# A change to a kernel

A Trainium2 kernel in raw Bass. Each change is traced through the code before it is run; then its result is given, and at the end why.

## The inputs

The reference program's inputs, by name, type and shape:

~~~text
x: float32 [8, 256, 512]
ctx_2048: float32 [8, 256, 512]
L0_xattn_gamma: float32 []
L0_ffn_gate_up_packed: int32 [2816, 64]
L0_ffn_gate_up_scales: float16 [4, 2816]
L0_ffn_down_packed: int32 [512, 176]
L0_ffn_down_scales: float16 [11, 512]
L1_xattn_Wq: float32 [512, 512]
L1_xattn_bq: float32 [512]
L1_xattn_Wkv: float32 [512, 1024]
L1_xattn_bkv: float32 [1024]
L1_xattn_Wp: float32 [512, 512]
L1_xattn_bp: float32 [512]
L1_ffn_w1: float32 [2048, 512]
L1_ffn_b1: float32 [2048]
L1_ffn_w2: float32 [512, 2048]
L1_ffn_b2: float32 [512]
~~~

## The kernel

This version passes the check below. Parts that the changes do not touch are left out, as marked.

~~~python
from collections import namedtuple
from contextlib import ExitStack
import concourse.bass as bass
from concourse import mybir
F32 = mybir.dt.float32
F16 = mybir.dt.float16
BF16 = mybir.dt.bfloat16
I16 = mybir.dt.int16
I32 = mybir.dt.int32
U8 = mybir.dt.uint8
ALU = mybir.AluOpType
ACT = mybir.ActivationFunctionType
AX = mybir.AxisListType
P = 128
B, SEQ, DM = 8, 256, 512
TOK = B * SEQ
# ... lines 17 to 19 left out
HT = P // D0
H1, D1 = 16, 32
FI = 1408
FG = FI // P
FF = 2048
FC = FF // P
TC = 512
NTC = TOK // TC
# ... lines 28 to 33 left out
ROUND = 1.5 * 2.0 ** 23
# ... lines 35 to 65 left out
def normalise_tiles(v, env, first, end):
    own = Counter(v, env["norm_own"], env["norm_count"])
    mv, ve, tmp, rstd, stats = (env[n] for n in ("mv", "norm_ve", "norm_tmp", "rstd", "stats"))
    at = slice(first, end)
    for t in range(first, end):
        last = own.count(v.bn_aggr(mv[:, t, :], stats[:, t, :]))
# ... lines 72 to 75 left out
def normaliser(v, env):
    normalise_tiles(v, env, 0, NT)
def build(nc, x_in, ctx_in, ctxT_in, gamma_in, gu_in, gus_in, dn_in, dns_in, wq_in, bq_in, wkv_in,
          bkv_in, bv_in, wp_in, bp_in, w1_in, b1_in, w2_in, b2_in, out):
    with ExitStack() as ctx:
        def sb(name, shape, dt):
            return ctx.enter_context(nc.sbuf_tensor(name, shape, dt))
        env = dict(nc=nc)
# ... lines 84 to 89 left out
        env["stats"] = sb("x_stats", [P, NT, 6], F32)
        env["norm_ve"], env["norm_tmp"] = sb("norm_ve", [P, NT], F32), sb("norm_tmp", [P, NT], F32)
        env["gamma"] = sb("gamma", [P, 1], F32)
# ... lines 93 to 98 stand in the diff
        env["w_gu"] = ffn_memory.enter_context(nc.sbuf_tensor("w_gu", [P, CH, 2 * FI], F16))
        env["gu_scale"] = ffn_memory.enter_context(nc.sbuf_tensor("gu_scale", [P, 2 * FG, CH], F32))
        env["first_xT"] = [ffn_memory.enter_context(nc.sbuf_tensor(f"first_xT_{n}", [P, TPC, CH, P], F16))
                           for n in ("hi", "lo")]
        env["first_turned"] = [ffn_memory.enter_context(nc.semaphore(f"first_turned_{n}")) for n in ("hi", "lo")]
        mix_rows(env, x_in, ctx_in, ctxT_in, gu_in, gus_in)
        env["ffn_done"] = {}
# ... lines 106 to 117 left out
        with ExitStack() as later:
            env["e_sum"] = later.enter_context(nc.sbuf_tensor("e_sum", [P, NT * H1 * 2], F32))
            rest, turn = project_and_ternary(env, w1_in, w2_in, b1_in, b2_in, out)
            attended, ahead = attend(env, wp_in, bp_in, turn)
        keys = keys_values_queries(env, ctxT_in, wkv_in, bkv_in, bv_in, wq_in, bq_in, ahead)
        with nc.Block() as block:
            @block.sync
            def _(sp):
                ffn.sync(sp)
                keys.sync(sp)
                attended.sync(sp)
                rest.sync(sp)
            @block.gpsimd
            def _(pool):
                ffn.gpsimd(pool)
                keys.gpsimd(pool)
                attended.gpsimd(pool)
                rest.gpsimd(pool)
            @block.vector
            def _(v):
                ffn.vector(v)
                keys.vector(v)
                attended.vector(v)
                rest.vector(v)
            @block.scalar
            def _(act):
                ffn.scalar(act)
                keys.scalar(act)
                attended.scalar(act)
                rest.scalar(act)
            @block.tensor
            def _(pe):
                ffn.tensor(pe)
                keys.tensor(pe)
                attended.tensor(pe)
                rest.tensor(pe)
def constants(env, gamma_in):
    nc, gamma = env["nc"], env["gamma"]
    with ExitStack() as ctx:
        g_loaded = ctx.enter_context(nc.semaphore("g_loaded"))
        blank = ctx.enter_context(nc.semaphore("blank"))
# ... lines 159 to 173 left out
        def _(pool):
            pool.iota(part[:, :], pattern=[[0, 1]], base=0, channel_multiplier=1).then_inc(numbered, 1)
            pool.memset(env["ones_f"][:, :], 1.0)
            pool.memset(env["id_f"][:, :], 0.0).then_inc(blank, 1)
            pool.memset(env["id_b"][:, :], 0.0).then_inc(blank, 1)
            pool.wait_ge(blank, 2)
# ... lines 180 to 182 left out
def mix_rows(env, x_in, ctx_in, ctxT_in, gu_in, gus_in):
    nc, x_sb, gamma, id_b = env["nc"], env["x_sb"], env["gamma"], env["id_b"]
    LC = DM // P
    NU = HT * LC
    RING = 3 * HT
# ... lines 188 to 204 left out
    with ExitStack() as ctx:
        def sb(name, shape, dt):
            return ctx.enter_context(nc.sbuf_tensor(name, shape, dt))
        def pb(name, shape, dt):
            return ctx.enter_context(nc.psum_tensor(name, shape, dt))
        def sem(name):
            return ctx.enter_context(nc.semaphore(name))
# ... lines 212 to 221 left out
        stats = sb("stats", [P, HT, 6], F32)
# ... lines 223 to 251 left out
        scored, maxed, part_own, parts_ready, turned, mrow_ready = (
            sem(f"m_{n}") for n in ("scored", "maxed", "part_own", "parts", "turned", "mrow"))
        tscored, exped, pv_done, o_read = (sem(f"m_{n}") for n in ("tscored", "exped", "pv_done", "o_read"))
        inverted, mixed_s, added, after_s, bits_s = (
            sem(f"m_{n}") for n in ("inverted", "mixed", "added", "after", "bits"))
# ... lines 257 to 271 left out
        def _(sp):
# ... lines 273 to 282 left out
            def fetch_v(j):
                if j >= 2:
                    sp.wait_ge(pv_done, NU * (j - 1))
# ... lines 286 to 317 left out
        def _(pool):
# ... lines 319 to 321 left out
            for b in range(2):
                pool.memset(rmax[b][:, NU:], 0.0).then_inc(masks, 1)
# ... lines 324 to 348 left out
            def keys(j):
                if j >= 3:
                    pool.wait_ge(tscored, NU * (j - 2))
                for h in range(HT):
                    pool.wait_ge(k_cut, 2 * j + h // 2 + 1)
                    pool.tensor_tensor(ks[j % 3][:, h, :], cs[j % 2][:, h, :], k_sub[:, h, :],
                                       ALU.subtract).then_inc(k_ready, 1)
# ... lines 356 to 391 left out
        def _(act):
# ... lines 393 to 409 left out
            def normalise(j, h):
                if h == 0:
                    act.wait_ge(normed, j + 1)
                act.activation(xs[j % 3][:, h, :], xs[j % 3][:, h, :], ACT.Identity, scale=ys[j % 2][:, h:h + 1],
                               bias=away[j % 2][:, h:h + 1]).then_inc(normal, 1)
# ... lines 415 to 463 left out
        def _(v):
# ... lines 465 to 510 left out
            def after(j):
# ... lines 512 to 650 left out
def gated_ffn(env, dn_in, dns_in):
    nc, x_sb, mv, rstd = (env[n] for n in ("nc", "x_sb", "mv", "rstd"))
    with ExitStack() as ctx:
        def sb(name, shape, dt):
            return ctx.enter_context(nc.sbuf_tensor(name, shape, dt))
        def pb(name, shape, dt):
            return ctx.enter_context(nc.psum_tensor(name, shape, dt))
        def sem(name):
            return env["sems"].enter_context(nc.semaphore(name))
        w_gu, gu_scale = env["w_gu"], env["gu_scale"]
        LAG = 3
# ... lines 662 to 679 left out
        turned = [env["first_turned"], [sem(f"g_turned_{n}") for n in ("hi", "lo")]]
        (xn_ready, hi_ready, lo_ready, grouped, scaled, folded, totalled, silu_ready, h_ready, y_done,
         squared, own_s, added, after_s) = (sem(f"g_{n}") for n in (
# ... lines 683 to 688 left out
        def sync(sp):
# ... lines 690 to 694 left out
            for t in range(1, NTC):
                if t >= 2:
                    sp.wait_ge(grouped, 2 * CH * FG * (t - 1))
                for s, ready in enumerate((hi_ready, lo_ready)):
                    sp.wait_ge(ready, TPC * t)
                    sp.dma_start_transpose(xT[t % 2][s][:, :, :, :].rearrange("p k c q -> p (k c) q").bitcast(I16),
                                           flat(halves[s][:, :, :]).bitcast(I16)).then_inc(turned[t % 2][s], 16)
        def gpsimd(pool):
            def low_part(t, k):
                pool.wait_ge(hi_ready, TPC * (t - 1) + k + 1)
                if t >= 2:
                    pool.wait_ge(turned[(t - 1) % 2][1], 16 * ((t - 1) // 2 + 1))
                pool.tensor_tensor(halves[1][:, k, :], xn[:, k, :], halves[0][:, k, :],
                                   ALU.subtract).then_inc(lo_ready, 1)
# ... lines 709 to 713 left out
            for t in range(NTC):
                for p in range(FG):
                    m = FG * t + p
                    for i in SIDES:
                        a, b = part_sum[0][i][m % 3], part_sum[1][i][m % 3]
                        pool.wait_ge(folded, 4 * m + 2 * i + 2)
                        pool.tensor_tensor(a[:, :], a[:, :], b[:, :], ALU.add).then_inc(totalled, 1)
# ... lines 721 to 724 left out
        def vector(v):
            def normalise(t, k):
# ... lines 727 to 729 left out
                v.tensor_scalar(xn[:, k, :], x_sb[:, at, :], mv[:, at, 0:1], rstd[:, at:at + 1],
                                ALU.subtract, ALU.mult).then_inc(xn_ready, 1)
# ... lines 732 to 741 left out
            def hidden(m):
                t, p = m // FG, m % FG
                v.wait_ge(silu_ready, m + 1)
                v.wait_ge(totalled, 2 * m + 2)
                if t >= 2:
                    v.wait_ge(y_done, TPC * (t - 1))
# ... lines 748 to 756 left out
            def finish_roots(t):
# ... lines 758 to 760 left out
                if t:
                    v.wait_ge(added, TPC * t)
                own.link(v.tensor_scalar(ve[:, :], square[t % 2][:, :], 1.0 / DM, RMS_EPS, ALU.mult, ALU.add))
                inverse_root(v, own, ve[:, :], root[:, :], tmp[:, :])
            def finish(t, k):
                xt = x_sb[:, t * TPC + k, :]
                v.scalar_tensor_tensor(out=xt, in0=y[t % 2][:, k, :], scalar=root[:, k:k + 1], in1=xt,
                                       op0=ALU.mult, op1=ALU.add).then_inc(added, 1)
            def after(t, k):
                at = t * TPC + k
                v.wait_ge(added, at + 1)
                v.bn_stats(env["stats"][:, at, :], x_sb[:, at, :]).then_inc(after_s, 1)
            def take_y(t, k):
                v.wait_ge(squared, TPC * t + k + 1)
                if t >= 2:
                    v.wait_ge(added, TPC * (t - 2) + k + 1)
# ... lines 777 to 810 left out
        def scalar(act):
            def high_part(t, k):
                act.wait_ge(xn_ready, TPC * (t - 1) + k + 1)
                if t >= 2:
                    act.wait_ge(turned[(t - 1) % 2][0], 16 * ((t - 1) // 2 + 1))
                    act.wait_ge(lo_ready, TPC * (t - 2) + k + 1)
                act.activation(halves[0][:, k, :], xn[:, k, :], ACT.Copy).then_inc(hi_ready, 1)
            def silu(m):
                gate = part_sum[0][0][m % 3]
                act.wait_ge(totalled, 2 * m + 1)
# ... lines 821 to 828 left out
            def square_y(t, k):
                n = TPC * t + k
                act.wait_ge(y_done, n + 1)
                if n:
                    act.wait_ge(squared, n)
                if t >= 2 and k == 0:
                    act.wait_ge(added, TPC * (t - 1))
# ... lines 836 to 840 left out
            for t in range(NTC):
                for p in range(FG):
# ... lines 843 to 854 left out
                    if p in SPLIT and t + 1 < NTC:
                        high_part(t + 1, SPLIT.index(p))
            silu(FG * NTC - 1)
            for k in range(TPC):
                square_y(NTC - 1, k)
        def tensor(pe):
# ... lines 861 to 876 left out
            def down(t, f, k):
# ... lines 878 to 887 left out
                if f == FG - 1:
                    mm.then_inc(y_done, 1)
# ... lines 890 to 896 left out
            for t in range(NTC):
                for s in range(2):
                    pe.wait_ge(turned[t % 2][s], 16 * (t // 2 + 1))
                for p in range(FG):
                    products = due(FG * t + p)
                    half = len(products) // 2
                    gate_up(t, p, 0)
                    for t_f_k in products[:half]:
                        down(*t_f_k)
                    gate_up(t, p, 1)
                    for t_f_k in products[half:]:
                        down(*t_f_k)
            for m in range(FG * NTC, FG * NTC + LAG):
# ... lines 910 to 912 left out
def keys_values_queries(env, ctxT_in, wkv_in, bkv_in, bv_in, wq_in, bq_in, ahead):
    nc, x_sb, KT, V, v_scale, QO, q_scale, id_f, mv, rstd = (env[n] for n in (
        "nc", "x_sb", "KT", "V", "v_scale", "QO", "q_scale", "id_f", "mv", "rstd"))
    NA, AHEAD, FIRST_SHOWN = 3, 4, 8
    show, piece = ahead
    NU = CH * NTC
    with ExitStack() as ctx:
        def sb(name, shape, dt):
            return ctx.enter_context(nc.sbuf_tensor(name, shape, dt))
        def pb(name, shape, dt):
            return ctx.enter_context(nc.psum_tensor(name, shape, dt))
        def sem(name):
            return env["sems"].enter_context(nc.semaphore(name))
        words = flat(QO[:, :, :]).bitcast(F32)
        wkv = words[:, 0:2 * CH * DM].rearrange("p (c n) -> p c n", c=CH)
        vT = [words[:, 2 * CH * DM + i * TOK:2 * CH * DM + (i + 1) * TOK] for i in range(2)]
# ... lines 929 to 935 left out
        rows = [sb(f"k_bias_{n}", [P, DM], BF16) for n in "kq"]
        ones_b = sb("k_ones", [P, P], BF16)
        kn = sb("k_kn", [P, DM], F32)
        khat, rest = sb("k_khat", [P, DM], F32), sb("k_rest", [P, DM], F32)
# ... lines 940 to 945 stand in the diff
        raw = [raw_k, halves[0]]
        xn = [vT[0][:, 0:DM], vT[0][:, DM:2 * DM]] + [khat, rest] * (NT // 2 - 1)
# ... lines 948 to 951 left out
        turned = [sem(f"k_turned{i}") for i in range(2)]
        v_turned, blank, b_own, v_own, k_own, q_own = (sem(f"k_{n}") for n in (
            "v_turned", "blank", "b_own", "v_own", "k_own", "q_own"))
        v_done, v_out, v_sized, v_ready = (sem(f"k_{n}") for n in ("v_done", "v_out", "v_sized", "v_ready"))
        k_done, k_read, khat_ready, rest_ready, lo_ready, high_ready = (sem(f"k_{n}") for n in (
            "k_done", "k_read", "khat", "rest", "lo", "high"))
        xn_ready, x_turned, xT_ready, q_done, q_read, row_ready, copied = (sem(f"k_{n}") for n in (
            "xn", "x_turned", "xT", "q_done", "q_read", "row", "copied"))
# ... lines 960 to 965 stand in the diff
        ORDER += [("k", t) for t in range(NU - AHEAD, NT)] + [("q", t) for t in range(NT)]
        SLOT = {item: s for s, item in enumerate(ORDER)}
# ... lines 968 to 977 left out
        def free(eng, g):
            if g >= 2:
                eng.wait_ge(turned[g % 2], 16 * (g // 2))
        def sync(sp):
# ... lines 982 to 987 left out
            def turn_values(c):
                sp.wait_ge(v_ready, c + 1)
                out = V[:, :, c * HT:(c + 1) * HT, :].rearrange("p t h d -> p t (h d)").bitcast(I16)
                sp.dma_start_transpose(out, vq[:, :].bitcast(I16)).then_inc(v_turned, 16)
            def turn_keys(t):
                sp.wait_ge(high_ready, 2 * t + 2)
                sp.wait_ge(lo_ready, t + 1)
                sp.dma_start_transpose(KT[:, :, t * P:(t + 1) * P].bitcast(I16),
                                       parts[t % 2][:, :, :, :].rearrange("p h k d -> p (h k d)").bitcast(I16)
                                       ).then_inc(turned[t % 2], 16)
            def turn_queries(t):
                if t == 0:
                    sp.wait_ge(k_done, NT)
                    sp.wait_ge(v_ready, CH)
                sp.wait_ge(copied, t + 1)
                sp.dma_start_transpose(QO[:, t * H1:(t + 1) * H1, :].bitcast(I16),
                                       parts[t % 2][:, :, :, :].rearrange("p h k d -> p (h k d)").bitcast(I16)
                                       ).then_inc(turned[t % 2], 16)
# ... lines 1006 to 1017 stand in the diff
            sp.dma_start(wq[:, :, :], wq_in.rearrange("(c p) n -> p c n", p=P)).then_inc(loaded[9], 16)
            for kind, i in ORDER:
                if kind == "v" and UNITS[i][1] == NTC - 1:
                    turn_values(UNITS[i][0])
                if kind == "k":
                    turn_keys(i)
                if kind == "q":
                    turn_queries(i)
# ... lines 1026 to 1031 stand in the diff
        def scalar(act):
            def values(u):
                c, n = UNITS[u]
                if u == 0:
                    act.wait_ge(loaded[1], 16)
                act.wait_ge(v_done, u + 1)
                if c >= 2:
# ... lines 1039 to 1044 stand in the diff
                free(act, t)
                act.activation(parts[b][:, :, 0, :], high_half(khat[:, :]), ACT.Copy).then_inc(high_ready, 1)
                act.wait_ge(rest_ready, t + 1)
                act.activation(parts[b][:, :, 1, :], high_half(rest[:, :]), ACT.Copy).then_inc(high_ready, 1)
            def transposed(t):
                act.wait_ge(x_turned, t + 1)
                if t == 0:
                    act.wait_ge(v_turned, 16 * CH)
# ... lines 1053 to 1055 left out
            def queries(t):
                p = parts[t % 2]
                act.wait_ge(row_ready, t + 1)
# ... lines 1059 to 1070 stand in the diff
                if kind == "q":
                    queries(i)
                    if i + 2 < NT:
                        transposed(i + 2)
        def vector(v):
            def bias_rows(i):
# ... lines 1077 to 1080 left out
                own.link(v.tensor_tensor(by_head(r[:, :]), high[0], high_half(b), ALU.subtract))
                own.link(v.tensor_tensor(by_head(khat[:, :]), high[1], high_half(r[:, :]), ALU.subtract))
# ... lines 1083 to 1086 left out
                own.link(v.scalar_tensor_tensor(out=by_head(rows[i][:, :]), in0=high_half(b),
                                                scalar=id_f[:, 0:1], in1=h3, op0=ALU.mult, op1=ALU.add))
            def values(u):
                c, n = UNITS[u]
                v.wait_ge(v_out, u + 1)
                v.tensor_reduce(v_max[:, c, n:n + 1], vT[c % 2][:, n * TC:(n + 1) * TC], AX.X, ALU.max,
                                apply_absolute_value=True).then_inc(v_sized, 1)
                if n == NTC - 1:
                    quantise(c, u)
            def quantise(c, u):
                own = Counter(v, v_own, 4 * c)
                at = slice(c, c + 1)
                v.wait_ge(v_sized, u + 1)
                own.link(v.reduce_max(v_scale[:, at], v_max[:, c, :], AX.X))
# ... lines 1101 to 1111 stand in the diff
                v.wait_ge(k_done, t + 1)
                own.link(v.tensor_reduce(scale[:, :], source, AX.X, ALU.max, apply_absolute_value=True))
                own.link(v.tensor_scalar(scale[:, :], scale[:, :], 1.0 / 127.0, Q_EPS, ALU.mult, ALU.max))
# ... lines 1115 to 1118 left out
                own.link(v.tensor_scalar(kn[:, :], kn[:, :], ROUND, ROUND, ALU.add, ALU.subtract))
# ... lines 1120 to 1124 left out
                v.tensor_tensor(by_head(rest[:, :]), by_head(khat[:, :]), high_half(khat[:, :]),
                                ALU.subtract).then_inc(rest_ready, 1)
                v.wait_ge(rest_ready, t + 1)
                free(v, t)
                v.tensor_tensor(parts[t % 2][:, :, 2, :], by_head(rest[:, :]), high_half(rest[:, :]),
                                ALU.subtract).then_inc(lo_ready, 1)
            def normalise(t):
                if t >= 4:
                    v.wait_ge(x_turned, t - 1)
                v.tensor_scalar(xn[t][:, :], x_sb[:, t, :], mv[:, t, 0:1], rstd[:, t:t + 1],
                                ALU.subtract, ALU.mult).then_inc(xn_ready, 1)
            def queries(t):
# ... lines 1137 to 1149 left out
                v.tensor_scalar(parts[t % 2][:, :, 0, :], by_head(kn[:, :]), ROUND, ROUND, ALU.add,
                                ALU.subtract).then_inc(row_ready, 1)
                v.wait_ge(row_ready, t + 1)
            bias_rows(0)
# ... lines 1154 to 1166 stand in the diff
                        normalise(0)
                        normalise(1)
# ... lines 1169 to 1181 left out
        def tensor(pe):
# ... lines 1183 to 1186 left out
            def values(u):
                c, n = UNITS[u]
# ... lines 1189 to 1193 left out
                mm.then_inc(v_done, 1)
            def keys(t):
# ... lines 1196 to 1202 stand in the diff
                pe.matmul(out[:, :], ones_b[:, :], rows[0][:, :], start=False, stop=True).then_inc(k_done, 1)
            def transpose(t):
# ... lines 1205 to 1210 left out
            def queries(t):
# ... lines 1212 to 1218 left out
                pe.matmul(out[:, :], ones_b[:, :], rows[1][:, :], start=False, stop=True).then_inc(q_done, 1)
            NEEDS = {0: (loaded[0], 32), 2: (loaded[2], 16), 4: (loaded[3], 16),
                     6: (loaded[4], 16), 8: (loaded[8], 16)}
            for s, (kind, i) in enumerate(ORDER):
# ... lines 1223 to 1230 left out
                if kind == "q":
# ... lines 1232 to 1234 left out
                    if i == FIRST_SHOWN:
                        pe.wait_ge(turned[0], 16 * (NT // 2 + 1))
                        pe.wait_ge(turned[1], 16 * NT // 2)
# ... lines 1238 to 1241 left out
def attend(env, wp_in, bp_in, turn):
# ... lines 1243 to 1247 left out
    NM, NS, NP, NW, NV, NB = 3, 2, 3, 3, 3, 2
    AHEAD, LAG, JOIN = 4, 4, 2
    FIRST_LOAD = 7
    OW = P // 2
    with ExitStack() as ctx:
        def sb(name, shape, dt):
            return ctx.enter_context(nc.sbuf_tensor(name, shape, dt))
        def pb(name, shape, dt):
            return ctx.enter_context(nc.psum_tensor(name, shape, dt))
        def sem(name):
            return env["sems"].enter_context(nc.semaphore(name))
# ... lines 1259 to 1263 left out
        top, low, bias = ([maxima[:, at + 2 * i:at + 2 * i + 2] for i in range(NB)] for at in (16, 20, 24))
# ... lines 1265 to 1267 left out
        shown, topped, joined, lowest, biased, scored, exped = (sem(f"a_{n}") for n in (
            "shown", "topped", "joined", "lowest", "biased", "scored", "exped"))
        turned = [sem(f"a_turned{i}") for i in range(NW)]
        widened, weighed, o_read = (sem(f"a_{n}") for n in ("widened", "weighed", "o_read"))
# ... lines 1272 to 1275 left out
        env["attended"] = dict(exped=exped, weighed=weighed, topped=(topped, N * PIECES), o_read=(o_read, NT),
# ... lines 1277 to 1295 left out
        def landed(i):
            return turned[i % NW], 16 * (i // NW + 1)
        def sync(sp):
            def fetch(c):
                sp.wait_ge(o_read, CH + 1)
# ... lines 1301 to 1305 left out
            for i in range(N):
# ... lines 1307 to 1309 left out
                sp.dma_start_transpose(pairs[i % NW][:, :, :],
                                       prob[i % NP][:, :].bitcast(I16)).then_inc(turned[i % NW], 16)
                if i % H1 == 0 and FIRST_LOAD <= i // H1 <= FIRST_LOAD + CH:
                    fetch(i // H1 - FIRST_LOAD)
        def tensor(pe):
# ... lines 1315 to 1323 left out
            def weigh(i, parity):
                t, h = i // H1, i % H1
                if parity == 0:
                    if h == 0 and t:
                        pe.wait_ge(o_read, t)
# ... lines 1329 to 1338 left out
            for i in range(N + LAG):
                for k in range(2):
                    if i + AHEAD < N:
                        if k == 0 and (i + AHEAD) % H1 == 0:
                            t = (i + AHEAD) // H1
                            pe.wait_ge(keys_done["turned"][t % 2], 16 * (NT // 2 + t // 2 + 1))
                        show(pe, i + AHEAD, 2 * k)
                        show(pe, i + AHEAD, 2 * k + 1)
# ... lines 1347 to 1354 left out
        def vector(v):
            def keep(t):
                v.wait_ge(weighed, H1 * (t + 1))
                v.tensor_copy(Of[:, t * H1 * OW:t * H1 * OW + DM], psO[:, :]).then_inc(o_read, 1)
            for i in range(N - AHEAD):
                piece(v, i + AHEAD, 0)
                if i >= LAG + H1 and (i - LAG) % H1 == 0:
                    keep((i - LAG) // H1 - 1)
                for c in range(1, PIECES):
                    piece(v, i + AHEAD, c)
            join(v, N // JOIN - 1)
        def gpsimd(pool):
            def offset(b):
                u = b % NB
                pool.wait_ge(joined, b + 1)
                pool.tensor_tensor(low[u], top[u], q_scale[:, JOIN * b:JOIN * (b + 1)],
                                   ALU.mult).then_inc(lowest, 1)
                pool.wait_ge(lowest, b + 1)
                if b >= NB:
                    pool.wait_ge(exped, 2 * JOIN * (b - NB + 1))
                pool.tensor_scalar(bias[u], low[u], -1.0, LN255, ALU.mult, ALU.add).then_inc(biased, 1)
            def widen(i):
                pool.wait_ge(*landed(i))
                if i >= NV:
                    pool.wait_ge(weighed, i - NV + 1)
# ... lines 1380 to 1389 stand in the diff
                    offset(i // JOIN + 2)
        def scalar(act):
            for i in range(N):
                for k in range(2):
                    g = 2 * i + k
                    act.wait_ge(scored, g + 1)
                    if k == 0:
                        act.wait_ge(biased, i // JOIN + 1)
                        if i >= NP:
                            act.wait_ge(*landed(i - NP))
                    act.activation(prob[i % NP][:, k * HK:(k + 1) * HK], psS[g % NS][:, :], ACT.Exp,
                                   scale=q_scale[:, i:i + 1], bias=bias[i // JOIN % NB][:, i % JOIN:i % JOIN + 1],
                                   accum_out=e_sum[:, g:g + 1]).then_inc(exped, 1)
        return Programs(sync, gpsimd, vector, scalar, tensor), (show, piece)
def project_and_ternary(env, w1_in, w2_in, b1_in, b2_in, out):
    nc, x_sb, V, QO, e_sum, v_scale, id_f, mv, rstd, stats = (env[n] for n in (
        "nc", "x_sb", "V", "QO", "e_sum", "v_scale", "id_f", "mv", "rstd", "stats"))
    LAG, RING, AHEAD = 3, 6, 8
    SPLIT = (5, 6, 7, 8)
    with ExitStack() as ctx:
        def sb(name, shape, dt):
            return ctx.enter_context(nc.sbuf_tensor(name, shape, dt))
        def pb(name, shape, dt):
            return ctx.enter_context(nc.psum_tensor(name, shape, dt))
        def sem(name):
            return env["sems"].enter_context(nc.semaphore(name))
# ... lines 1416 to 1426 left out
        oT = [early[:, (2 + i) * DM:(3 + i) * DM].rearrange("p (c n) -> p c n", n=P) for i in range(2)]
        h = [sb(f"t_h{i}", [P, TC], F32) for i in range(3)]
# ... lines 1429 to 1435 stand in the diff
        psU = [pb(f"t_psU{i}", [P, TC], F32) for i in range(3)] + [last_up]
        psX = [m[:, :].rearrange("p (c n) -> p c n", n=P) for m in psU[0:2]]
        w_loaded = [sem(f"t_w{i}_loaded") for i in range(2)]
# ... lines 1439 to 1447 stand in the diff
        w_in = env["wp_loaded"]
        Of = flat(QO[:, :, :]).bitcast(F32)
# ... lines 1450 to 1457 left out
        def transpose(pe, t):
            pe.wait_ge(o_ready, t + 1)
            if t >= 2:
                pe.wait_ge(oT_ready, CH * (t - 1))
            for c in range(CH):
                tr = pe.transpose(psX[t % 2][:, c, :], o[t % 2][:, c * P:(c + 1) * P], id_f[:, :])
            tr.then_inc(turned, 1)
        def project(pe, t):
            pe.wait_ge(oT_ready, CH * (t + 1))
            if t == TPC - 1:
                pe.wait_ge(*env["attended"]["o_read"])
            if t >= TPC:
                pe.wait_ge(added, t - TPC + 1)
# ... lines 1471 to 1473 left out
            mm.then_inc(y_done, 1)
        def turn(pe, i):
            if i == 0:
                pe.wait_ge(*env["attended"]["topped"])
                transpose(pe, 0)
                transpose(pe, 1)
            if i == 1:
                pe.wait_ge(w_in, 16 * (CH + 1))
                pe.wait_ge(env["attended"]["exped"], 2 * H1 * NT)
# ... lines 1483 to 1485 left out
        def sync(sp):
# ... lines 1487 to 1496 left out
            def store(j):
                sp.wait_ge(added, NT + j + 1)
                sp.dma_start(out[j * P:(j + 1) * P, :], x_sb[:, j, :]).then_inc(out_s, 16)
            sp.wait_ge(*env["attended"]["scored"])
# ... lines 1501 to 1503 left out
            sp.wait_ge(*env["attended"]["o_read"])
# ... lines 1505 to 1507 left out
            for t in range(NTC):
                if t + 1 < NTC:
                    turn_rows(t + 1)
                for k in range(TPC):
# ... lines 1512 to 1519 stand in the diff
                own.link(v.tensor_tensor(part[:, :, 0], part[:, :, 0], part[:, :, 1], ALU.add))
                own.link(v.tensor_scalar(part[:, :, 0], part[:, :, 0], SUBNORMAL, None, ALU.mult))
                own.link(v.reciprocal(part[:, :, 0], part[:, :, 0]))
            def divide(t):
                if t >= 2:
                    v.wait_ge(turned, t - 1)
                src = Of[:, t * H1 * OW:t * H1 * OW + DM].rearrange("p (h d) -> p h d", d=D1)
                v.tensor_tensor(o[t % 2].rearrange("p (h d) -> p h d", d=D1), src,
                                sums_of[:, t * H1:(t + 1) * H1, 0].unsqueeze(2).to_broadcast((P, H1, D1)),
                                ALU.mult).then_inc(o_ready, 1)
            def project(t):
                v.wait_ge(biased, t + 1)
                v.wait_ge(y_done, t + 1)
                v.tensor_tensor(x_sb[:, t, :], x_sb[:, t, :], psD[t % TPC][:, :], ALU.add).then_inc(added, 1)
                v.wait_ge(added, t + 1)
                v.bn_stats(stats[:, t, :], x_sb[:, t, :]).then_inc(after_s, 1)
            def normalise(t, k):
# ... lines 1537 to 1539 left out
                if t == 1:
                    v.wait_ge(turned, NT)
                v.tensor_scalar(xn(t, k), x_sb[:, at, :], mv[:, at, 0:1], rstd[:, at:at + 1],
                                ALU.subtract, ALU.mult).then_inc(xn_ready, 1)
            def low_part(t, k):
                at = slice(k * DM, (k + 1) * DM)
                v.wait_ge(hi_ready, TPC * t + k + 1)
                v.tensor_tensor(halves[1][:, at], xn(t, k), halves[0][:, at], ALU.subtract).then_inc(lo_ready, 1)
            def scales(own):
                v.wait_ge(totalled, 1)
                own.link(v.tensor_scalar(scale[:, :], psU[2][:, 0:2], 1.0 / (FF * DM), Q_EPS, ALU.mult, ALU.max))
                own.link(v.reciprocal(inv[:, :], scale[:, :]))
            def clip(i, f):
# ... lines 1553 to 1555 left out
                v.tensor_scalar(src, src, 1.0, ROUND, ALU.min, ALU.add).then_inc(w_clipped[i], 1)
            def split(m):
                v.wait_ge(h_hi, m + 1)
                v.tensor_tensor(hT[1][:, m % RING, :], h[m % 3][:, :], hT[0][:, m % RING, :],
                                ALU.subtract).then_inc(h_split, 1)
            def with_bias(t, k):
                xt = x_sb[:, TPC * t + k, :]
                v.tensor_tensor(xt, xt, b2[:, :], ALU.add).then_inc(biased, 1)
            def finish(t, k):
                xt, n = x_sb[:, TPC * t + k, :], NT + TPC * t + k + 1
                v.wait_ge(biased, n)
                v.wait_ge(y_done, n)
                v.tensor_tensor(xt, psD[k][:, :], xt, ALU.add).then_inc(added, 1)
            def keep_last():
                v.wait_ge(attended["weighed"], NT * H1)
                v.tensor_copy(Of[:, (NT - 1) * H1 * OW:(NT - 1) * H1 * OW + DM],
                              env["psO"][:, :]).then_inc(attended["o_read"][0], 1)
                v.wait_ge(*attended["o_read"])
            attended = env["attended"]
            own = Counter(v, own_s)
            v.wait_ge(attended["exped"], 2 * H1 * (NT - 1))
            v.wait_ge(attended["o_read"][0], NT - 1)
# ... lines 1578 to 1582 left out
            for t in range(NT):
                xt = x_sb[:, t, :]
                v.tensor_tensor(xt, xt, bp, ALU.add).then_inc(biased, 1)
                if t + 2 < NT:
                    divide(t + 2)
                if t == 1:
                    keep_last()
                    v.wait_ge(attended["exped"], 2 * H1 * NT)
                    invert(own, NT - 1, NT)
                if t == 4:
                    v.wait_ge(after_s, TPC)
# ... lines 1594 to 1604 left out
                if t == 11:
                    v.wait_ge(w_summed, 2 * WS)
                    v.reduce_sum(sums[:, :], env["w_sums"][:, :].rearrange("p (w s) -> p w s", s=WS),
                                 AX.X).then_inc(summed, 1)
# ... lines 1609 to 1615 left out
            for t in range(NTC):
                for p in range(FC):
                    m = FC * t + p
                    if t == 0 and AHEAD + p < FC:
                        clip(0, AHEAD + p)
                    if t == 0:
                        clip(1, p)
                    if m == 1:
                        v.wait_ge(after_s, NT)
# ... lines 1625 to 1629 left out
                    if t + 1 < NTC and p - 1 in SPLIT:
                        low_part(t + 1, SPLIT.index(p - 1))
                    if t + 1 < NTC and p in SPLIT:
                        normalise(t + 1, SPLIT.index(p))
                    if p >= FC - TPC:
                        with_bias(t, p - FC + TPC)
            for k in range(TPC):
                finish(NTC - 1, k)
        def scalar(act):
            def scaled(t):
                act.wait_ge(turned, t + 1)
                if t >= 2:
                    act.wait_ge(y_done, t - 1)
                for c in range(CH):
                    act.activation(oT[t % 2][:, c, :], psX[t % 2][:, c, :], ACT.Copy,
                                   scale=v_scale[:, c:c + 1]).then_inc(oT_ready, 1)
            def sum_part(n):
                if n % WS == 0:
                    act.wait_ge(w_loaded[n // WS], 16)
                if n:
                    act.wait_ge(w_summed, n)
                act.activation(junk, words[:, n * WP:(n + 1) * WP], ACT.Abs,
                               accum_out=env["w_sums"][:, n:n + 1]).then_inc(w_summed, 1)
# ... lines 1653 to 1657 left out
            def whole(i, f):
                act.wait_ge(w_clipped[i], 2 * f + 2)
                dst = w1q(f).rearrange("p (c n) -> p c n", n=P) if i == 0 else w2q(f)
                act.activation(dst, raw[i][:, f], ACT.Identity, bias=less_round[:, :]).then_inc(w_ready[i], 1)
            def gelu(m):
# ... lines 1663 to 1665 left out
                if m == 2:
                    act.wait_ge(w_summed, 2 * WS)
                act.activation(h[m % 3][:, :], psU[m % 4][:, :], ACT.Gelu,
                               bias=b1[:, m % FC:m % FC + 1]).then_inc(h_ready, 1)
            def high(m):
                act.wait_ge(h_ready, m + 1)
                if m >= RING:
                    t, f = (m - RING) // FC, (m - RING) % FC
                    if f == FC - 1:
                        act.wait_ge(y_done, NT + TPC * (t + 1))
# ... lines 1676 to 1678 left out
            for t in range(NT):
# ... lines 1680 to 1684 left out
                    high_part(0, 0)
                    high_part(0, 1)
# ... lines 1687 to 1694 stand in the diff
            for f in range(4, AHEAD):
                whole(0, f)
            act.wait_ge(b_in, 32)
            act.wait_ge(lo_ready, TPC)
            for t in range(NTC):
                for p in range(FC):
# ... lines 1701 to 1703 left out
                    if m == 0:
                        act.wait_ge(biased, NT)
                    if t == 0 and AHEAD + p < FC:
                        whole(0, AHEAD + p)
                    if t == 0:
                        whole(1, p)
                    if t + 1 < NTC and p in SPLIT:
                        high_part(t + 1, SPLIT.index(p))
        def tensor(pe):
            def total():
                pe.wait_ge(summed, 1)
                pe.matmul(psU[2][:, 0:2], env["ones_f"][:, :], sums[:, :], start=True, stop=True).then_inc(totalled, 1)
# ... lines 1716 to 1728 left out
            def down(g):
# ... lines 1730 to 1733 left out
                for k in range(TPC):
                    if f == 0:
                        pe.wait_ge(added, NT + TPC * (t - 1) + k + 1)
# ... lines 1737 to 1739 left out
                    if f == FC - 1:
                        mm.then_inc(y_done, 1)
# ... lines 1742 to 1755 left out
            pe.wait_ge(oT_ready, CH * NT)
            for t in range(NTC):
# ... lines 1758 to 1761 left out
            for g in range(FC * NTC - LAG, FC * NTC):
                down(g)
        return Programs(sync, gpsimd, vector, scalar, tensor), turn
def lay_out(inputs):
    import numpy as np
    f = {n: np.asarray(a) for n, a in inputs.items()}
    rows = np.ascontiguousarray
    ctx = f["ctx_2048"].reshape(TOK, DM)
    return {
        "in_x": rows(f["x"].reshape(TOK, DM)),
        "in_ctx": rows(ctx),
        "in_ctxT": rows(ctx.T),
        "in_gamma": rows(f["L0_xattn_gamma"].reshape(1)),
        "in_gu": rows(np.repeat(f["L0_ffn_gate_up_packed"].T, 8, axis=0)),
        "in_gus": rows(f["L0_ffn_gate_up_scales"].reshape(CH, 2 * FG, P).transpose(2, 1, 0)),
        "in_dn": rows(np.repeat(f["L0_ffn_down_packed"].T, 8, axis=0)),
        "in_dns": rows(f["L0_ffn_down_scales"].reshape(FG * DM)),
        "in_wq": rows(f["L1_xattn_Wq"]),
# ... lines 1780 to 1801 left out
~~~

## The check

Each version is built for the chip and then run in the instruction-level simulator with its race detector on. The run must end, and the outputs must be finite and agree with the reference within bounds. A version can fail by a data race, a semaphore race, a deadlock, NaN or inf, wrong values, a read of memory that it has not written, or a refusal by the build. The simulator fills memory that was never written with NaN and refuses most reads of bytes that still belong to an earlier tile. The race detector takes semaphore waits and drains, with what follows from them, as order. Queue order serves between TensorE's matmuls and transposes, except in the row-tile case below; on another engine it does not order a compute instruction's write after an earlier compute instruction's read, whatever the distance. It also counts as data races, when nothing orders them, two engines on one PSUM bank and 32-partition quadrant, reads included; two matmuls from different row tiles of one tiling mode into one bank and quadrant; and two Pool instructions in which different Q7 cores both read or both write the same 16 partitions, the cores being counted from each operand's start partition. A wait on an engine's compute instruction covers its earlier compute instructions. Most reads of SBUF or PSUM bytes last written under another tensor's name are refused, padding included.

## Change 1, to the kernel above

~~~diff
--- before.py
+++ after.py
@@ -93,6 +93,7 @@
         env["part"], env["shift"] = sb("part", [P, 1], I32), sb("shift", [P, 1], I32)
         env["sems"] = ctx.enter_context(ExitStack())
         env["early"] = sb("early", [P, 7 * DM], F32)
+        env["less_round"] = sb("less_round", [P, 1], F32)
         env["norm_own"], env["norm_count"] = ctx.enter_context(nc.semaphore("norm_own")), 0
         constants(env, gamma_in)
         ffn_memory = ctx.enter_context(ExitStack())
@@ -940,6 +941,7 @@
         scale, inv = sb("k_scale", [P, H1], F32), sb("k_inv", [P, H1], F32)
         parts = [sb(f"k_parts{i}", [P, H1, 4, D1], BF16) for i in range(2)]
         vq = sb("k_vq", [P, TOK], BF16)
+        less_round = env["less_round"]
         v_max = sb("k_v_max", [P, CH, NTC], F32)
         v_inv = sb("k_v_inv", [P, CH], F32)
         halves = [vq[:, i * TOK // 2:(i + 1) * TOK // 2].bitcast(F32) for i in range(2)]
@@ -960,6 +962,7 @@
         env["keys_done"] = dict(turned=turned, values=(v_turned, 16 * CH), read=(q_read, NT), xT=(xT_ready, NT))
         heads = (P, H1, D1)
         UNITS = [(2 * (u // 8) + u % 2, u % 8 // 2) for u in range(NU)]
+        LAST = [u for u in range(NU) if UNITS[u][1] == NTC - 1]
         ORDER = [("v", u) for u in range(AHEAD)]
         for i in range(NU - AHEAD):
             ORDER += [("k", i), ("v", AHEAD + i)]
@@ -1006,12 +1009,13 @@
             fetch_wv(wv_first, 0, 0)
             fetch_ctx(0, 0)
             sp.dma_start(raw[0], bkv_in[0:DM].partition_broadcast(P)).then_inc(loaded[5], 16)
-            for done in ("products", "rows", "taken"):
-                sp.wait_ge(*env["ffn_done"][done])
+            sp.wait_ge(*env["ffn_done"]["products"])
             sp.dma_start(bv[:, :], bv_in).then_inc(loaded[1], 16)
             fetch_ctx(1, 2)
             sp.dma_start(wkv[:, :, 0:DM], wkv_in[:, 0:DM].rearrange("(c p) n -> p c n", p=P)).then_inc(loaded[7], 16)
             fetch_ctx(2, 3)
+            sp.wait_ge(*env["ffn_done"]["rows"])
+            sp.wait_ge(*env["ffn_done"]["taken"])
             sp.dma_start(raw[1][:, :], bq_in.partition_broadcast(P)).then_inc(loaded[6], 16)
             fetch_ctx(3, 4)
             fetch_wv(wkv[:, :, DM + 2 * P:2 * DM], 2, 8)
@@ -1026,6 +1030,7 @@
         def gpsimd(pool):
             for done in ("products", "rows", "taken"):
                 pool.wait_ge(*env["ffn_done"][done])
+            pool.memset(less_round[:, :], -ROUND).then_inc(blank, 1)
             pool.memset(ones_b[:, :], 1.0).then_inc(blank, 1)
             for b in range(2):
                 pool.memset(parts[b][:, :, 3, :], 0.0).then_inc(blank, 1)
@@ -1039,6 +1044,13 @@
                     act.wait_ge(v_ready, c - 1)
                 act.activation(vT[c % 2][:, n * TC:(n + 1) * TC], bank("v", u)[:, :], ACT.Identity,
                                bias=bv[:, c:c + 1]).then_inc(v_out, 1)
+            def whole(c):
+                act.wait_ge(v_own, 4 * (c + 1))
+                if c:
+                    act.wait_ge(v_turned, 16 * c)
+                act.activation(vq[:, :].rearrange("p (c k m) -> p c k m", k=2, m=P),
+                               vT[c % 2].rearrange("p (c m k) -> p c k m", k=2, m=P), ACT.Identity,
+                               bias=less_round[:, :]).then_inc(v_ready, 1)
             def keys(t):
                 b = t % 2
                 act.wait_ge(khat_ready, t + 1)
@@ -1059,12 +1071,14 @@
                 act.activation(p[:, :, 1:3, :], p[:, :, 0, :].unsqueeze(2).to_broadcast((P, H1, 2, D1)),
                                ACT.Copy).then_inc(copied, 1)
             nc.scalar.preload_act_table_set(LOG_SET)
-            act.wait_ge(blank, 3)
+            act.wait_ge(blank, 4)
             for kind, i in ORDER:
                 if kind == "v":
                     values(i)
                 if kind == "k":
                     keys(i)
+                    if i + AHEAD in LAST:
+                        whole(LAST.index(i + AHEAD))
                     if i == NT - 2:
                         transposed(0)
                         transposed(1)
@@ -1101,11 +1115,6 @@
                 own.link(v.tensor_scalar(v_scale[:, at], v_scale[:, at], 1.0 / 127.0, Q_EPS, ALU.mult, ALU.max))
                 own.link(v.reciprocal(v_inv[:, at], v_scale[:, at]))
                 own.link(v.tensor_scalar(vT[c % 2], vT[c % 2], v_inv[:, at], ROUND, ALU.mult, ALU.add))
-                if c:
-                    v.wait_ge(v_turned, 16 * c)
-                v.tensor_scalar(vq[:, :].rearrange("p (c k m) -> p c k m", k=2, m=P),
-                                vT[c % 2].rearrange("p (c m k) -> p c k m", k=2, m=P), ROUND, None,
-                                ALU.subtract).then_inc(v_ready, 1)
             def keys(t):
                 own = Counter(v, k_own, 4 * t)
                 source = by_head(bank("k", t)[:, :])
@@ -1154,13 +1163,12 @@
             for kind, i in ORDER:
                 if kind == "v":
                     values(i)
-                    if i == 5:
+                    if i == 1:
+                        v.wait_ge(*env["ffn_done"]["stats"])
+                        normaliser(v, env)
                         v.wait_ge(b_own, 5)
                         bias_rows(1)
                         v.wait_ge(b_own, 10)
-                    if i == 7:
-                        v.wait_ge(*env["ffn_done"]["stats"])
-                        normaliser(v, env)
                 if kind == "k":
                     if i == NT - 2:
                         v.wait_ge(v_ready, CH)
@@ -1196,7 +1204,7 @@
                 if t == 0:
                     pe.wait_ge(loaded[7], 16)
                     pe.wait_ge(b_own, 5)
-                    pe.wait_ge(blank, 1)
+                    pe.wait_ge(blank, 2)
                 out = bank("k", t)
                 for i in range(CH):
                     pe.matmul(out[:, :], context(t // TPC)[:, i, t % TPC * P:(t % TPC + 1) * P], wkv[:, i, 0:DM], start=(i == 0), stop=False)
@@ -1380,10 +1388,10 @@
                 both = flat(pairs[i % NW][:, :, :]).bitcast(U8).rearrange("p (n k) -> p k n", k=2)
                 pool.tensor_copy(wide[i % NV][:, :, :, :].rearrange("p k c q -> p k (c q)"),
                                  both).then_inc(widened, 1)
+            offset(0)
+            offset(1)
             for b in range(2):
                 pool.wait_ge(env["keys_done"]["turned"][b], 16 * NT)
-            offset(0)
-            offset(1)
             for i in range(N):
                 widen(i)
                 if i % JOIN == 0 and i // JOIN + 2 < N // JOIN:
@@ -1429,7 +1437,7 @@
         hT = [sb(f"t_hT_{n}", [P, RING, TC], F16) for n in ("hi", "lo")]
         b1, b2 = sb("t_b1", [P, FC], F32), sb("t_b2", [P, DM], F32)
         sums, scale, inv = (sb(f"t_{n}", [P, 2], F32) for n in ("sums", "scale", "inv"))
-        less_round = sb("t_less_round", [P, 1], F32)
+        less_round = env["less_round"]
         junk = h[2][:, :].bitcast(BF16)
         last_up = pb("t_psU3", [P, TC], F32)
         psD = [pb(f"t_psD{k}", [P, DM], F32) for k in range(TPC)]
@@ -1439,9 +1447,9 @@
         x_turned = [sem(f"t_x_turned{i}") for i in range(2)]
         w_ready = [sem(f"t_w{i}_ready") for i in range(2)]
         w_clipped = [sem(f"t_w{i}_clipped") for i in range(2)]
-        (w_summed, own_s, blank, biased, o_ready, turned, oT_ready, y_done, added, after_s, summed, totalled,
+        (w_summed, own_s, biased, o_ready, turned, oT_ready, y_done, added, after_s, summed, totalled,
          b_in, out_s) = (sem(f"t_{n}") for n in (
-             "w_summed", "own", "blank", "biased", "o_ready", "turned", "oT_ready", "y_done", "added", "after",
+             "w_summed", "own", "biased", "o_ready", "turned", "oT_ready", "y_done", "added", "after",
              "summed", "totalled", "b_in", "out"))
         xn_ready, hi_ready, lo_ready, upped, h_ready, h_hi, h_split, downed = (sem(f"t_{n}") for n in (
             "xn", "hi", "lo", "upped", "h", "h_hi", "h_split", "downed"))
@@ -1512,8 +1520,7 @@
                     store(TPC * t + k)
             sp.wait_ge(out_s, 16 * NT)
         def gpsimd(pool):
-            pool.wait_ge(*env["attended"]["o_read"])
-            pool.memset(less_round[:, :], -ROUND).then_inc(blank, 1)
+            pass
         def vector(v):
             def invert(own, first, end):
                 part = sums_of[:, first * H1:end * H1, :]
@@ -1687,8 +1694,6 @@
                 if t == 10:
                     high_part(0, 2)
                     high_part(0, 3)
-                if t == 14:
-                    act.wait_ge(blank, 1)
                 if t >= 14:
                     whole(0, 2 * (t - 14))
                     whole(0, 2 * (t - 14) + 1)
~~~

### Trace

1. Hunks, in order.
 - `env["less_round"] = sb("less_round", [P, 1], F32)`: a new long-lived buffer of 4 bytes per partition.
 - `less_round = env["less_round"]` in the keys phase: an alias.
 - `LAST`: the list of value units that close a column block c.
 - SP: the three waits on `ffn_done` are split. `products` stands before the load of `bv`, `fetch_ctx(1, 2)`, the `wkv` load and `fetch_ctx(2, 3)`; `rows` and `taken` stand after them.
 - Pool: a memset of `less_round` with an increment of `blank`, so `blank` ends at 4.
 - ACT: `whole(c)` reads `vT[c % 2]`, writes `vq`, increments `v_ready`; the wait on `blank` goes to 4; `whole` is called in the "k" branch.
 - Vector: the write of `vq` and its wait on `v_turned` leave `quantise`; the normaliser and `bias_rows(1)` move to unit 1.
 - PE: the wait on `blank` goes from 1 to 2.
 - Attention Pool: `offset(0)` and `offset(1)` stand before the waits on `turned`.
 - Last phase: `less_round` is the shared buffer; its memset, the semaphore `t_blank` and ACT's wait on it go.

2. `less_round`. Who writes it before it is read? Pool's `pool.memset(less_round[:, :], -ROUND).then_inc(blank, 1)` is the only printed writer, under this very name. ACT reads it as `bias` in both `whole` functions, and ACT's program has `act.wait_ge(blank, 4)` ahead of the first value unit. The four increments are `less_round`, `ones_b` and two `parts` memsets, all from Pool. The later phase runs on the same ACT queue after that wait, so the removed `act.wait_ge(blank, 1)` has a replacement. No other printed line of that phase uses its old `blank`.

3. PE's count. `pe.wait_ge(blank, 2)` guards `ones_b`. The memset order is `less_round` (1), `ones_b` (2), `parts[0]` (3), `parts[1]` (4). Value 2 arrives with the memset of `ones_b`, the same guard as 1 gave before.

4. `whole` as an instruction. Output `vq` as p c k m with TOK = 2048 elements, input `vT` as p c k m with m stepping by 2: three free dimensions, SBUF to SBUF, fp32 in, BF16 out, a [P, 1] bias. The Trainium skill's ScalarE page allows per-partition pointer bias. Subtracting ROUND from a value near it leaves a whole number of at most 127, which BF16 holds. The operand is legal and the value right.

5. Numbers for `LAST`. NTC = 4; `UNITS = [(2 * (u // 8) + u % 2, u % 8 // 2) ...]` with NU = CH * NTC = 16 (CH = DM / P = 4, its own line is left out; UNITS' grouping fits it).
 - u = 6 gives (0, 3), u = 7 gives (1, 3), u = 14 gives (2, 3), u = 15 gives (3, 3).
 - So `LAST` = [6, 7, 14, 15] and index = c. The indices agree with the blocks.

6. The order of `whole` among ACT's work. The item list is v0, v1, v2, v3, and then from `ORDER += [("k", i), ("v", AHEAD + i)]`: k0, v4, k1, v5, k2, v6, k3, v7, and so on, with AHEAD = 4. The call is
 `if i + AHEAD in LAST: whole(LAST.index(i + AHEAD))` inside `if kind == "k"`.
 First trips: k0 gives 4, not in the list; k1 gives 5, no; k2 gives 6, yes, so `whole(0)` is issued right after `keys(2)`. Is v6 already behind it? The list says no: ("v", 6) is the item after ("k", 2). Hence ACT issues v0 to v5 and k0 to k2, then `whole(0)`, and only afterwards `values(6)`.

7. What `whole(0)` waits for. `act.wait_ge(v_own, 4 * (c + 1))` is `v_own >= 4` for c = 0. The printed increments of `v_own` are those of `quantise`, through `own = Counter(v, v_own, 4 * c)` and four links: `reduce_max`, `tensor_scalar`, `reciprocal`, `tensor_scalar`. The first `quantise` is reached in Vector's `values(u)` under `if n == NTC - 1`, so at u = 6 for c = 0.
 - Vector's `values(6)` begins with `v.wait_ge(v_out, 7)`.
 - `v_out` is incremented by ACT's `values(u)` only, once per unit. ACT has done units 0 to 5, so `v_out` = 6.
 - The seventh increment is `values(6)` on ACT, queued behind `whole(0)`.

8. Could something break the ring? ACT's waits are taken in its stream order; the Trainium skill says ScalarE's queue is strict FIFO, so `values(6)` cannot pass the blocked wait. The other Counters on Vector in the keys phase are named `b_own`, `k_own` and `q_own`, and `norm_own` for the normaliser; none touches `v_own`. The body of `Counter` is left out, but a semaphore at 0 cannot reach 4 without an increment, and all printed ones for `v_own` lie behind `v_out >= 7`. The ring is ACT `whole(0)` → Vector `quantise(0, 6)` → ACT `values(6)` → ACT `whole(0)`. It holds on every schedule. The later call at k3 would have the same fault for c = 1, and k10 and k11 for c = 2 and 3.

9. Does the run get as far as `whole(0)`? Before it come `keys(0)` to `keys(2)` on ACT, which need Vector's `keys` and PE's products. Vector at unit 1 waits on `ffn_done["stats"]`, runs the normaliser, then `v.wait_ge(b_own, 5)` and `bias_rows(1)`, which needs the load of `raw[1]`. SP issues that load after its waits on `rows` and `taken`, events of the previous phase, so it comes. PE runs ahead through v6 without ACT's v6. ACT reaches the ring.

10. Remaining places. With the split SP waits, `bv`, `wkv[:, :, 0:DM]` and the context pieces of `fetch_ctx(1, 2)` and `fetch_ctx(2, 3)` are loaded once `products` holds, while `rows` and `taken` may still be open. `wkv` lies in `QO`; where `bv` and the context buffers lie over the earlier phase is left out, so whether `rows` or `taken` guarded those bytes cannot be settled. A race there would be met earlier than the ring, but it is only possible.

11. `raw[1]` lies in `vq` (`halves[0]`). `bias_rows(1)` is followed by `v.wait_ge(b_own, 10)` on Vector, and the first write of `vq` waits for `v_own`, counted later on the same engine. That reuse would be ordered.

12. `offset(0)` and `offset(1)` ahead of Pool's `turned` waits: they wait on `joined`, and read `q_scale` and `top`. `joined` comes from Vector's `join` in left-out lines; a block pair that has been joined follows its scores, and those follow the queries. The move gives no certain fault.

13. Weighing. The one certain fault is that `whole(c)` sits one item before the value unit that it depends on, on the same in-order engine. The possible race of step 10 ranks below it, because nothing printed shows an overlap. The forecast is that ACT stands at `v_own >= 4` with `v_out` at 6 and the run never ends.

Verdict before the run: it deadlocks (chance of passing: 3 in 100).

### Result

The version deadlocked.

~~~text
DeadlockException: Deadlock detected!
simulate(): machine quiescent with 34 timeline(s) still parked — deadlock:
  core 0 I-13758: parked on SemWait { wait: SyncWait { sync_type: semaphore, id: 233, ant_name: Some("k_v_own"), wait_mode: sem_ge_imm, wait_value: Some(4), wait_reg: None }, receive_overhead_ns: 8 }
  core 0 I-17473: parked on SemWait { wait: SyncWait { sync_type: semaphore, id: 237, ant_name: Some("k_v_out"), wait_mode: sem_ge_imm, wait_value: Some(7), wait_reg: None }, receive_overhead_ns: 29 }
  core 0 I-5870: parked on SemWait { wait: SyncWait { sync_type: semaphore, id: 239, ant_name: Some("k_v_ready"), wait_mode: sem_ge_imm, wait_value: Some(1), wait_reg: None }, receive_overhead_ns: 0 }
  core 0 I-7024: parked on SemWait { wait: SyncWait { sync_type: semaphore, id: 207, ant_name: Some("a_joined"), wait_mode: sem_ge_imm, wait_value: Some(1), wait_reg: None }, receive_overhead_ns: 35 }
[cut]
~~~

## Trying a fix

Steps 6 to 8 found this fault. `k_v_own` at 4 is the wait in ACT's `whole(0)`, `k_v_out` at 7 is the value that Vector's wait in `values(6)` also needs, and `k_v_ready` at 1 fits SP's `turn_values(0)`; the message is cut. `whole(c)` must stand behind its value unit; one key item later serves all four blocks.

~~~diff
--- before.py
+++ after.py
@@ -1078,6 +1078,6 @@
                 if kind == "k":
                     keys(i)
-                    if i + AHEAD in LAST:
-                        whole(LAST.index(i + AHEAD))
+                    if i + AHEAD - 1 in LAST:
+                        whole(LAST.index(i + AHEAD - 1))
                     if i == NT - 2:
                         transposed(0)
~~~

The calls now follow k3, k4, k11 and k12, behind v6, v7, v14 and v15, so `v_out` reaches 7 before ACT waits for `v_own`. `whole(0)` and `whole(1)` still precede `values(8)` and `values(9)`, which need `v_ready` at 1 and 2, and `keys(3)` needs only `turn_keys(1)`. No count or space changes. The split SP waits and the early offsets, resting on left-out memory, may hide a race; passing is the likelier end. Chance of passing: 73 in 100.

The patched version passed the check.

The run confirms that the version ends within its bounds with `whole(c)` one key item later; it was not run on a chip. The patch cures the fault and gives up no part of the change. The moved `offset` calls and split SP waits were not tested alone. "needs only `turn_keys(1)`" is false: `keys(3)` also waits for `khat_ready` and `rest_ready`; of SP's transposes it needs that one.

## Why change 1 failed

The rule comes from the code and from the ScalarE queue's strict FIFO order in the Trainium skill: a wait must not stand ahead of the instruction, on the same queue, that leads to its increment.

In the kernel before the change Vector wrote `vq` inside `quantise`, so no ACT wait stood there. A chip would hang too: ACT cannot pass its own wait.

The trace in hindsight. Steps 6 to 8 decided it and hold. Step 9's claim that PE runs ahead through v6 rested on left-out lines of PE's `values`; the result shows that ACT reached its wait. Step 10's doubt over the split SP waits, and step 12's over the moved `offset` calls, concern lines that stay in the patched version, whose run reported no race; that settles the simulator only, not the chip. Step 10 also rested on a left-out layout.

To carry over. When work moves to another engine's in-order queue, list that queue item by item and check that every instruction of that queue on which the moved work's wait depends is issued before the wait, including those that feed the other engine.
